# A change to a kernel

A Trainium2 kernel in raw Bass. Each change is traced through the code before it is run; then its result is given, and at the end why.

## The inputs

From the reference program:

~~~python
kernel_name = 'mk_seq_postln_d1_jaxref_r4_5cb9ad'
_drawn_inputs = setup_inputs
def setup_inputs(seed: int=0):
    np.random.seed(seed)
    _w = jnp.asarray
    def _L0_attn_setup():
        import jax, jax.numpy as jnp
        import numpy as np
        B, S, E, H = (2, 512, 256, 16)
        D = E // H
        key = jax.random.key(seed)
        ks = jax.random.split(key, 8)
        hidden_states = jax.random.normal(ks[0], (B, S, E), dtype=jnp.float32)
        Wq = jax.random.normal(ks[1], (E, E), dtype=jnp.float32) * 0.02
        Wk = jax.random.normal(ks[2], (E, E), dtype=jnp.float32) * 0.02
        Wv = jax.random.normal(ks[3], (E, E), dtype=jnp.float32) * 0.02
        bq = jnp.zeros((E,), jnp.float32)
        bk = jnp.zeros((E,), jnp.float32)
        bv = jnp.zeros((E,), jnp.float32)
        eye = jnp.eye(E, dtype=jnp.float32)
        Wfq = eye + jax.random.normal(ks[4], (E, E), dtype=jnp.float32) * 0.02
        Wfk = eye + jax.random.normal(ks[5], (E, E), dtype=jnp.float32) * 0.02
        bfq = jnp.zeros((E,), jnp.float32)
        bfk = jnp.zeros((E,), jnp.float32)
        return dict(hidden_states=hidden_states, Wq=Wq, bq=bq, Wk=Wk, bk=bk, Wv=Wv, bv=bv, Wfq=Wfq, bfq=bfq, Wfk=Wfk, bfk=bfk)
    _L0_attn_in = _L0_attn_setup()
    def _L0_ffn_setup():
        import jax, jax.numpy as jnp
        import numpy as np
        B, S, D, T = (4, 1024, 256, 8)
        key = jax.random.key(seed)
        k1, k2, k3, k4 = jax.random.split(key, 4)
        x = jax.random.normal(k1, (B, S, D), dtype=jnp.float32)
        tile_sigs = jax.random.normal(k2, (T, D), dtype=jnp.float32)
        bound = 1.0 / np.sqrt(D)
        W = jax.random.uniform(k3, (T, D, D), minval=-bound, maxval=bound, dtype=jnp.float32)
        b = jax.random.uniform(k4, (T, D), minval=-bound, maxval=bound, dtype=jnp.float32)
        return {'x': x, 'tile_sigs': tile_sigs, 'W': W, 'b': b}
    _L0_ffn_in = _L0_ffn_setup()
    _d = {'L0_attn_hidden_states': _L0_attn_in['hidden_states'], 'L0_attn_Wq': _L0_attn_in['Wq'], 'L0_attn_bq': _L0_attn_in['bq'], 'L0_attn_Wk': _L0_attn_in['Wk'], 'L0_attn_bk': _L0_attn_in['bk'], 'L0_attn_Wv': _L0_attn_in['Wv'], 'L0_attn_bv': _L0_attn_in['bv'], 'L0_attn_Wfq': _L0_attn_in['Wfq'], 'L0_attn_bfq': _L0_attn_in['bfq'], 'L0_attn_Wfk': _L0_attn_in['Wfk'], 'L0_attn_bfk': _L0_attn_in['bfk'], 'L0_ffn_tile_sigs': _L0_ffn_in['tile_sigs'], 'L0_ffn_W': _L0_ffn_in['W'], 'L0_ffn_b': _L0_ffn_in['b']}
    _x0 = _d['L0_attn_hidden_states']
    _d['L0_attn_hidden_states'] = jax.random.normal(jax.random.fold_in(jax.random.key(seed), 1), (4, 1024, 256), dtype=_x0.dtype)
    del _x0
    return _d
def setup_inputs(seed=0):
    import zlib
    import numpy as np
    out = dict(_drawn_inputs(seed))
    spreads = {'L0_attn_bq': (0.0, 0.8),
     'L0_attn_bk': (0.0, 0.723),
     'L0_attn_bv': (0.0, 0.1),
     'L0_attn_bfq': (0.0, 0.414),
     'L0_attn_bfk': (0.0, 0.8)}
    factors = {'L0_attn_Wq': 3.13, 'L0_attn_Wfq': 3.15}
    for name, (base, spread) in spreads.items():
        noise = np.random.default_rng([zlib.crc32(name.encode()), seed]).standard_normal(out[name].shape)
        drawn = base * np.exp(spread * noise) if base else spread * noise
        out[name] = jnp.asarray(drawn.astype(out[name].dtype))
    for name, factor in factors.items():
        out[name] = (out[name] * factor).astype(out[name].dtype)
    return out
~~~

## The kernel

This version passes the check below. Parts that the changes do not touch are left out, as marked.

~~~python
from contextlib import ExitStack
import concourse.bass as bass
from concourse import mybir
F32 = mybir.dt.float32
F32R = mybir.dt.float32r
F16 = mybir.dt.float16
I32 = mybir.dt.int32
ALU = mybir.AluOpType
ACT = mybir.ActivationFunctionType
AX = mybir.AxisListType.X
P = 128
HEADS = 16
EPS = 1e-5
BATCH = 8
CHUNK = 4
NT = 32
def front_slot(t):
    return 2 * t
def pair_slot(p):
    return 4 * p + 20
def ctx_slot(t):
    return pair_slot(t // 2) + (1 if t % 2 == 0 else 3)
def kv_slot(b):
    return front_slot(BATCH * b + BATCH - 1) + 5
def g_slot(t):
    b = t // BATCH
    return max(front_slot(t) + 3, kv_slot(b - 1) + 2 if b else 0)
GROUP_SIZES = [8, 4, 4, 4, 4, 4, 4]
GROUP_FIRST = [sum(GROUP_SIZES[:g]) for g in range(len(GROUP_SIZES))]
GROUP_MOST = max(GROUP_SIZES)
def group_slot(g):
    return pair_slot((GROUP_FIRST[g] + GROUP_SIZES[g]) // 2 - 1)
CUTS = [16, 24, 28, 32]
ROW_TILES = [8, 8, 4, 19]
PHASE_FIRST = [sum(ROW_TILES[:k]) for k in range(len(CUTS))]
WORD = 8
WORD_FIRST = [sum(-(-c // WORD) for c in ROW_TILES[:k]) for k in range(len(CUTS) + 1)]
EXPERT_TILES = 39
GROUP = 4
CUT_GROUP = [max(g for g in range(len(GROUP_SIZES)) if GROUP_FIRST[g] < c) for c in CUTS]
EARLY_SLOT = 72
PACED = 12
SLOTS = 150
def c_slot(n):
    return EARLY_SLOT + 2 * n if n < PACED else EARLY_SLOT + 2 * PACED + n - PACED
def group_of(n):
    return range(n - n % GROUP, min(n - n % GROUP + GROUP, EXPERT_TILES))
def ends_group(n):
    return n == group_of(n)[-1]
def group_cols(n):
    return slice(group_of(n)[0], group_of(n)[-1] + 1)
NORM_SLOTS = []
for _n in range(EXPERT_TILES):
    _slot = c_slot(group_of(_n)[-1]) + 6 + (_n % GROUP) * (2 if _n < PACED - GROUP else 1)
    NORM_SLOTS.append(max([_slot] + [other + 1 for other in NORM_SLOTS[-1:]]))
def norm_slot(n):
    return NORM_SLOTS[n]
def at(slot_of, count, lag=0):
    out = {}
    for i in range(count):
        out.setdefault(slot_of(i) + lag, []).append(i)
    return out
def build(nc, x, xT, Wq, Wk, WfqT, WfkT, WvT, bq, bk, bv, bfq, bfk, sigsT, W, b, out):
    N, E = x.shape
    X = W.shape[0]
    BATCHES = 4
    assert NT == N // P == BATCHES * BATCH and E == 2 * P
    assert EXPERT_TILES == (N + X * (P - 1)) // P == sum(ROW_TILES)
    for cut, first, count in zip(CUTS[:-1], PHASE_FIRST, ROW_TILES):
        assert first + count <= (cut * P - X * (P - P // P) + X - 1) // P
    HW = E // HEADS
    HH = HEADS // 2
    KVW = P + HH
    ROW = E + 8
    REGION = N + P
    FILL = X * REGION
    WORDS = WORD_FIRST[-1]
    MOST = 24
    PAIRS = NT // 2
    XT_RING, X_RING, E_RING, ET_RING, Y_RING, XS_RING = 4, 16, 4, 11, 8, 8
    rows = nc.dram_tensor("routed_rows", (FILL + P, ROW), F32, kind="Internal").ap()
    with ExitStack() as ctx:
        def sb(name, shape, dt=F32):
            return ctx.enter_context(nc.sbuf_tensor(name, shape, dt))
        def sem(name):
            return ctx.enter_context(nc.semaphore(name))
        def sems(name, n):
            return [sem(f"{name}{i}") for i in range(n)]
# ... lines 89 to 104 left out
        before = sb("before", [P, P], F16)
        ones = sb("ones", [P, P], F16)
        one_col = sb("one_col", [P, 1])
        ones_x = sb("ones_x", [P, X])
# ... lines 109 to 116 left out
        place_value = sb("place_value", [P, WORD])
        filler = sb("filler", [P, ROW])
        neg_s = sb("neg_s", [P, 3, 2, E])
        neg_max = sb("neg_max", [P, 3, 2])
# ... lines 121 to 133 left out
        y = sb("y", [P, Y_RING, E])
        stats = sb("stats", [P, NT, 6])
        mv = sb("mv", [P, NT, 2])
        lnv = sb("lnv", [P, NT])
        rstd = sb("rstd", [P, NT])
        nmr = sb("nmr", [P, NT])
        x1 = sb("x1", [P, NT, ROW])
        x1T = sb("x1T", [P, 2, 2, 2, P])
        best = sb("best", [P, GROUP_MOST])
# ... lines 143 to 145 left out
        at_row = sb("at_row", [P, GROUP_MOST, X])
        row_of = sb("row_of", [P, NT], I32)
        count_i = sb("count_i", [P, X], I32)
        tiles_i = sb("tiles_i", [P, X], I32)
# ... lines 150 to 158 left out
        off_f = sb("off_f", [P, MOST])
        exp_f = sb("exp_f", [P, MOST])
        packed = sb("packed", [P, MOST])
        packed_f = sb("packed_f", [P, MOST // WORD])
        row_tab = sb("row_tab", [P, EXPERT_TILES + WORD], I32)
        expert_tab = sb("expert_tab", [P, WORDS], I32)
        pad_tab = sb("pad_tab", [P, X], I32)
        xs = sb("xs", [P, XS_RING, ROW])
        xs_id = sb("xs_id", [P, EXPERT_TILES], I32)
        xsT = sb("xsT", [P, 4, 2, P])
        yc = sb("yc", [P, Y_RING, E])
        c_stats = sb("c_stats", [P, EXPERT_TILES, 6])
        c_mv = sb("c_mv", [P, EXPERT_TILES, 2])
        c_lnv = sb("c_lnv", [P, EXPERT_TILES])
        c_rstd = sb("c_rstd", [P, EXPERT_TILES])
        c_nmr = sb("c_nmr", [P, EXPERT_TILES])
        o_sb = sb("o_sb", [P, Y_RING, E])
        assert X ** WORD <= 1 << 24
        low = [ctx.enter_context(nc.psum_tensor(f"bank{i}", [P, 512], F32)) for i in range(3)]
        pair_banks = ctx.enter_context(nc.psum_tensor("pair_banks", [P, 2, 512], F32))
        high = [ctx.enter_context(nc.psum_tensor(f"bank{i}", [P, 512], F32)) for i in range(5, 8)]
        bank = low + [pair_banks[:, i, :] for i in range(2)] + high
        fold_ps, fold_row_ps = bank[2][:, :], bank[6][:, 0:E]
        proj_ps = [bank[i][:, :].rearrange("p (k e) -> p k e", k=2) for i in range(2)]
        eT_ps = bank[2][:, 0:E].rearrange("p (c t) -> p c t", c=2)
        ctx_pair = pair_banks[:, :, 0:2 * KVW].rearrange("p t (h e) -> p t h e", h=2)
        x1T_ps = bank[5][:, :].rearrange("p (t c n) -> p t c n", t=2, c=2)
        score_ps = bank[6][:, 0:GROUP_MOST * X].rearrange("p (t e) -> p t e", t=GROUP_MOST)
        rank_ps = bank[6][:, GROUP_MOST * X:2 * GROUP_MOST * X].rearrange("p (t e) -> p t e", t=GROUP_MOST)
        count_ps = bank[6][:, 2 * GROUP_MOST * X:2 * GROUP_MOST * X + X]
        gT_ps = bank[7][:, :].rearrange("p (c e) -> p c e", c=2)
        kv_ps = bank[7][:, 0:E].rearrange("p (h e) -> p h e", h=2)
        ksum_ps = bank[7][:, E:E + 2]
        def f_bank(n):
            return n % 2 if n < PHASE_FIRST[-1] else (0, 1, 3)[n % 3]
        def xsT_bank(n):
            return (2, 7)[n % 2] if n < PHASE_FIRST[-1] else (2, 7, 4)[n % 3]
        def last_in_bank(bank_of, n):
            same = [m for m in range(n) if bank_of(m) == bank_of(n)]
            return same[-1] if same else None
        def f_ps(n):
            return bank[f_bank(n)][:, 0:E]
        def xsT_ps(n):
            return bank[xsT_bank(n)][:, 0:E].rearrange("p (c t) -> p c t", c=2)
        wk_loaded, wq_loaded, wv_loaded = sem("wk_loaded"), sem("wq_loaded"), sem("wv_loaded")
        sigs_loaded, wx_loaded, fill_stored = sem("sigs_loaded"), sem("wx_loaded"), sem("fill_stored")
        ones_ready, consts, consts_v = sem("ones_ready"), sem("consts"), sem("consts_v")
        sign_step, sign_ready, prep, w_ready = sem("sign_step"), sem("sign_ready"), sem("prep"), sem("w_ready")
        b_widened, fold_ready, fold_high, fold_saved = sem("b_widened"), sem("fold_ready"), sem("fold_high"), sem("fold_saved")
        xT_loaded, x_loaded = sems("xT_loaded", 2), sems("x_loaded", X_RING // CHUNK)
        xTs_high, xTs_ready = sem("xTs_high"), sem("xTs_ready")
        proj_ready, neg_ready, exp_ready = sem("proj_ready"), sem("neg_ready"), sem("exp_ready")
        rz_ready, ekn_ready, g_done, esum_ready = sem("rz_ready"), sem("ekn_ready"), sem("g_done"), sem("esum_ready")
        gT_saved, kv_ready, ksum_ready = sem("gT_saved"), sem("kv_ready"), sem("ksum_ready")
        kv_biased, kvd_ready = sem("kv_biased"), sem("kvd_ready")
        eT_ready, eT_saved, ctx_ready = sem("eT_ready"), sem("eT_saved"), sem("ctx_ready")
        rden_ready, ctxn_ready, y_ready = sem("rden_ready"), sem("ctxn_ready"), sem("y_ready")
        stats_ready, mv_ready, lnv_ready = sem("stats_ready"), sem("mv_ready"), sem("lnv_ready")
        rstd_ready, nmr_ready, x1_ready = sem("rstd_ready"), sem("nmr_ready"), sem("x1_ready")
        x1T_ready, x1T_saved, scored = sem("x1T_ready"), sem("x1T_saved"), sem("scored")
        best_ready, is_best_ready, ranked_best = sem("best_ready"), sem("is_best_ready"), sem("ranked_best")
        first_ready, onehot_ready, rank_ready = sem("first_ready"), sem("onehot_ready"), sem("rank_ready")
# ... lines 221 to 223 left out
        row_tab_ready, expert_tab_ready = sem("row_tab_ready"), sem("expert_tab_ready")
        pads_ready, pads_stored = sem("pads_ready"), sem("pads_stored")
        xs_loaded, xs_id_saved = sems("xs_loaded", XS_RING), sem("xs_id_saved")
        xsT_ready, xsT_saved = sem("xsT_ready"), sem("xsT_saved")
# ... lines 228 to 230 left out
        CONSTS = 11 + WORD
        def halves(ap):
            return ap.rearrange("(c p) w -> p c w", c=2)
        def in_all(ap):
            return ap.rearrange("(o w) -> o w", o=1).to_broadcast([P, ap.shape[0]])
        def pair_of(p):
            return slice(2 * p, 2 * p + 2)
        def ring_pair(p, ring):
            return slice(2 * p % ring, 2 * p % ring + 2)
        def esums(t):
            return t // BATCH * (BATCH - 1) + max(t % BATCH, 1)
        def phase_of(cut_list, t):
            return min(k for k, cut in enumerate(cut_list) if t < cut)
        def expert_phase(n):
            return max(k for k, first_n in enumerate(PHASE_FIRST) if first_n <= n)
        def starts_word(n):
            return (n - PHASE_FIRST[expert_phase(n)]) % WORD == 0
        def load_experts(engine, n):
            k = expert_phase(n)
            engine.wait_ge(expert_tab_ready, k + 1)
            w = WORD_FIRST[k] + (n - PHASE_FIRST[k]) // WORD
            return engine.value_load(expert_tab[0:1, w:w + 1], min_val=0, max_val=X ** WORD - 1)
        def expert_columns(word, n):
            bits, i = X.bit_length() - 1, (n - PHASE_FIRST[expert_phase(n)]) % WORD
            return bass.ds(((word >> (bits * i)) & (X - 1)) * E, E)
        def projected(t):
            return t + 2 if t else 1
        splits = at(front_slot, NT, -3)
        fronts, ctxs = at(front_slot, NT), at(ctx_slot, NT)
        pairs = at(pair_slot, PAIRS)
        groups = at(group_slot, len(GROUP_SIZES))
        gs, kvs = at(g_slot, NT), at(kv_slot, BATCHES)
        tiles_c, norms_c = at(c_slot, EXPERT_TILES), at(norm_slot, EXPERT_TILES)
        cut_at = {group_slot(g): k for k, g in enumerate(CUT_GROUP)}
        def scatter_slot(t):
            g = max(g for g in range(len(GROUP_SIZES)) if GROUP_FIRST[g] <= t)
            return group_slot(g) + 15 + t - GROUP_FIRST[g]
        scatters = at(scatter_slot, NT)
        block = ctx.enter_context(nc.Block())
        @block.sync
        def _(sp):
            def load_xT(c):
                if c >= 2:
                    sp.wait_ge(xTs_ready, CHUNK * (c - 1))
                sp.dma_start(xT_sb[:, c % 2, :, :], halves(xT[:, c * CHUNK * P:(c + 1) * CHUNK * P])
                             ).then_inc(xT_loaded[c % 2], 16)
            def load_x(c):
                ring = X_RING // CHUNK
                if c >= ring:
                    sp.wait_ge(y_ready, CHUNK // 2 * (c - ring + 1))
                sp.dma_start(x_sb[:, c % ring * CHUNK:c % ring * CHUNK + CHUNK, :],
                             x[c * CHUNK * P:(c + 1) * CHUNK * P, :].rearrange("(t p) e -> p t e", p=P)
                             ).then_inc(x_loaded[c % ring], 16)
            sp.dma_start(w_raw[:, 0], halves(Wk)).then_inc(wk_loaded, 16)
            sp.dma_start(w_raw[:, 1], halves(WfkT)).then_inc(wk_loaded, 16)
            load_xT(0)
            sp.dma_start(w_raw[:, 2], halves(Wq)).then_inc(wq_loaded, 16)
            sp.dma_start(w_raw[:, 3], halves(WfqT)).then_inc(wq_loaded, 16)
            load_x(0)
            load_xT(1)
            load_x(1)
            sp.dma_start(sigs[:, :, :], halves(sigsT)).then_inc(sigs_loaded, 16)
            sp.dma_start(wvT_sb[:, :, :], halves(WvT)).then_inc(wv_loaded, 16)
            sp.dma_start(bv_row[:, :], in_all(bv)).then_inc(wv_loaded, 16)
            for c in range(2, NT // CHUNK):
                load_xT(c)
                load_x(c)
                if c == 3:
                    for h in range(2):
                        sp.dma_start(w_sb[:, h, :].rearrange("p (x e) -> p x e", x=X),
                                     W[:, h * P:(h + 1) * P, :].rearrange("x p e -> p x e")).then_inc(wx_loaded, 16)
                if c == 4:
                    sp.dma_start(bias_sb[:, :], in_all(b.rearrange("x e -> (x e)"))).then_inc(wx_loaded, 16)
            def first_rows(n, count):
                return nc.values_load_multi_w_load_instructions(
                    row_tab[0:1, n:n + count], engines=[mybir.EngineType.SP], min_val=0, max_val=FILL)[1]
            for k, (first_n, count) in enumerate(zip(PHASE_FIRST, ROW_TILES)):
                last = k == len(CUTS) - 1
                if last:
                    sp.wait_ge(pads_ready, 1)
                    for e in range(X):
                        end = sp.value_load(pad_tab[0:1, e:e + 1], min_val=0, max_val=FILL)
                        sp.dma_start(rows[bass.ds(end, P), :], filler[:, :]).then_inc(pads_stored, 16)
                sp.wait_ge(row_tab_ready, k + 1)
                for n in range(first_n, first_n + count):
                    if n % GROUP == 0:
                        start = first_rows(n, GROUP)
                    if n == first_n:
                        sp.wait_ge(rows_stored[k], 16 * (CUTS[k] - (CUTS[k - 1] if k else 0)))
                        if last:
                            sp.wait_ge(pads_stored, 16 * X)
                            sp.wait_ge(fill_stored, 16)
                    if n >= XS_RING and n % GROUP == 0:
                        sp.wait_ge(xs_id_saved, n // GROUP - XS_RING // GROUP + 1)
                    sp.dma_start(xs[:, n % XS_RING, :], rows[bass.ds(start[n % GROUP], P), :]
                                 ).then_inc(xs_loaded[n % XS_RING], 16)
            for slot in range(Y_RING):
                sp.wait_ge(out_stored[slot], 16 * len(range(slot, EXPERT_TILES, Y_RING)))
        @block.gpsimd
        def _(pool):
            pool.memset(ones[:, :], 1.0).then_inc(ones_ready, 1)
            pool.memset(ident[:, :], 0.0).then_inc(consts, 1)
            pool.memset(head_mask[:, :], 1.0).then_inc(consts, 1)
            pool.memset(before[:, :], 1.0).then_inc(consts, 1)
            pool.memset(eps[:, :], EPS).then_inc(consts, 1)
            pool.memset(one_col[:, :], 1.0).then_inc(consts, 1)
            pool.memset(ones_x[:, :], 1.0).then_inc(consts, 1)
            pool.memset(base[:, X:X + 1], float(FILL // P)).then_inc(consts, 1)
            for i in range(WORD):
                pool.memset(place_value[:, i:i + 1], float(X ** i)).then_inc(consts, 1)
            pool.iota(iota_j[:, :], pattern=[[1, MOST]], base=0, channel_multiplier=0).then_inc(consts, 1)
            pool.iota(iota_i[:, 0:X], pattern=[[-1, X]], base=X, channel_multiplier=0).then_inc(consts, 1)
            pool.iota(iota_i[:, X:2 * X], pattern=[[REGION // P, X]], base=0, channel_multiplier=0).then_inc(consts, 1)
            pool.memset(filler[:, :], 0.0).then_inc(consts, 1)
            pool.wait_ge(consts, CONSTS)
            pool.affine_select(out=ident[:, :], in_=ident[:, :], compare_op=ALU.not_equal, fill=1.0, base=0,
                               pattern=[[-1, P]], channel_multiplier=1).then_inc(consts_v, 1)
            pool.affine_select(out=before[:, :], in_=before[:, :], compare_op=ALU.is_ge, fill=0.0, base=-1,
                               pattern=[[1, P]], channel_multiplier=-1).then_inc(consts_v, 1)
            pool.affine_select(out=head_mask[:, :], in_=head_mask[:, :], compare_op=ALU.is_ge, fill=0.0, base=0,
                               pattern=[[-HW, HH]], channel_multiplier=1).then_inc(consts_v, 1)
            pool.iota(filler[:, E:E + 1].bitcast(I32), pattern=[[0, 1]], base=N,
                      channel_multiplier=0).then_inc(consts_v, 1)
            pool.memset(x1[:, :, E:ROW], 0.0).then_inc(consts_v, 1)
            pool.wait_ge(consts_v, 5)
            pool.affine_select(out=head_mask[:, :], in_=head_mask[:, :], compare_op=ALU.is_ge, fill=0.0,
                               base=HW - 1, pattern=[[HW, HH]], channel_multiplier=-1).then_inc(consts_v, 1)
            pool.iota(x1[:, :, E].bitcast(I32), pattern=[[P, NT]], base=0, channel_multiplier=1).then_inc(consts_v, 1)
            pool.dma_start(rows[FILL:FILL + P, :], filler[:, :]).then_inc(fill_stored, 16)
            last_row, last_token = pool.to_reg(FILL + P - 1), pool.to_reg(N - 1)
            pool.wait_ge(consts_v, 7)
            def expert_weights(c):
                pool.wait_ge(wx_loaded, 48)
                v = w_sb[:, c, :].rearrange("p (x e) -> p x e", x=X)[:, :, c * P:(c + 1) * P]
                pool.tensor_tensor(v, v, ident[:, None, :].to_broadcast([P, X, P]), ALU.add).then_inc(w_ready, 1)
            def sum_keys(t):
                b, k = divmod(t, BATCH)
                if k == 0:
                    return
# ... lines 370 to 378 left out
            def scatter_x1(t):
                g = max(g for g in range(len(GROUP_SIZES)) if GROUP_FIRST[g] <= t)
                pool.wait_ge(row_ready, g + 1)
                pool.wait_ge(x1_ready, t + 1)
                pool.indirect_dma_start(
                    out=rows, out_offset=bass.IndirectOffsetOnAxis(ap=row_of[:, t:t + 1], axis=0),
                    in_=x1[:, t, :], in_offset=None, bounds_check=last_row,
                    oob_is_err=False).then_inc(rows_stored[phase_of(CUTS, t)], 16)
            def scatter_out(n):
                pool.wait_ge(xs_id_saved, n // GROUP + 1)
                pool.wait_ge(f_normed, n + 1)
                pool.indirect_dma_start(
                    out=out, out_offset=bass.IndirectOffsetOnAxis(ap=xs_id[:, n:n + 1], axis=0),
                    in_=o_sb[:, n % Y_RING, :], in_offset=None, bounds_check=last_token,
                    oob_is_err=False).then_inc(out_stored[n % Y_RING], 16)
# ... lines 394 to 403 left out
        def _(act):
# ... lines 405 to 409 left out
            def save_eT(t):
                act.wait_ge(eT_ready, t + 1)
                if t >= ET_RING:
                    act.wait_ge(ctx_ready, t - ET_RING + 1)
                act.copy(eT_sb[:, t % ET_RING], eT_ps).then_inc(eT_saved, 1)
            def scale_keys(t):
                act.wait_ge(rz_ready, t + 1)
                if t >= E_RING:
                    act.wait_ge(g_done, t - E_RING + 1)
                    act.wait_ge(esum_ready, esums(t - E_RING))
                act.activation(ekn[:, t % E_RING, :], ek[:, t % 2, :], ACT.Copy,
                               scale=rz[:, t % 2:t % 2 + 1]).then_inc(ekn_ready, 1)
            def deviations(p):
                act.wait_ge(mv_ready, p + 1)
                act.activation(lnv[:, pair_of(p)], mv[:, pair_of(p), 1], ACT.Ln, bias=eps[:, 0:1]).then_inc(lnv_ready, 1)
                act.wait_ge(lnv_ready, p + 1)
                act.activation(rstd[:, pair_of(p)], lnv[:, pair_of(p)], ACT.Exp, scale=-0.5).then_inc(rstd_ready, 1)
            def save_x1T(p):
                act.wait_ge(x1T_ready, p + 1)
                if p >= 2:
                    act.wait_ge(scored, p - 1)
                act.copy(x1T[:, p % 2], x1T_ps).then_inc(x1T_saved, 1)
            def save_gT(b):
                act.wait_ge(g_done, BATCH * (b + 1))
                if b:
                    act.wait_ge(kv_ready, b)
                act.copy(gT_sb[:, :, :], gT_ps).then_inc(gT_saved, 1)
            def normalise(t):
                act.wait_ge(nmr_ready, t // 2 + 1)
                act.activation(x1[:, t, 0:E], y[:, t % Y_RING, :], ACT.Identity, scale=rstd[:, t:t + 1],
                               bias=nmr[:, t:t + 1]).then_inc(x1_ready, 1)
            def key_exponents(t):
                act.wait_ge(neg_ready, 2 * t + 1)
                act.activation(ek[:, t % 2, :], neg_s[:, t % 3, 0, :], ACT.Exp, scale=-1.0,
                               bias=neg_max[:, t % 3, 0:1], accum_out=zsum[:, t % 2:t % 2 + 1]).then_inc(exp_ready, 1)
            def query_exponents(t):
                act.wait_ge(neg_ready, 2 * t + 2)
                if t >= E_RING:
                    act.wait_ge(eT_ready, t - E_RING + 1)
                act.activation(eq[:, t % E_RING, :], neg_s[:, t % 3, 1, :], ACT.Exp, scale=-1.0,
                               bias=neg_max[:, t % 3, 1:2]).then_inc(exp_ready, 1)
            def save_xsT(n):
                act.wait_ge(xsT_ready, n + 1)
                if n >= 4:
                    act.wait_ge(f_ready, n - 3)
                act.copy(xsT[:, n % 4], xsT_ps(n)).then_inc(xsT_saved, 1)
                if ends_group(n):
                    first_n, last_n = group_of(n)[0], group_of(n)[-1]
                    act.copy(xs_id[:, group_cols(n)],
                             xs[:, first_n % XS_RING:last_n % XS_RING + 1, E].bitcast(I32)).then_inc(xs_id_saved, 1)
            def expert_deviations(n):
                cols = group_cols(n)
                act.wait_ge(f_mv, n // GROUP + 1)
                act.activation(c_lnv[:, cols], c_mv[:, cols, 1], ACT.Ln, bias=eps[:, 0:1]).then_inc(f_lnv, 1)
                act.wait_ge(f_lnv, n // GROUP + 1)
                act.activation(c_rstd[:, cols], c_lnv[:, cols], ACT.Exp, scale=-0.5).then_inc(f_rstd, 1)
            def normalise_expert(n):
                slot = n % Y_RING
                act.wait_ge(f_nmr, n // GROUP + 1)
                if n >= Y_RING:
                    act.wait_ge(out_stored[slot], 16 * (n // Y_RING))
                act.activation(o_sb[:, slot, :], yc[:, slot, :], ACT.Identity, scale=c_rstd[:, n:n + 1],
                               bias=c_nmr[:, n:n + 1]).then_inc(f_normed, 1)
# ... lines 473 to 498 left out
        def _(dve):
            def widen(i, loaded):
                dve.wait_ge(loaded, 64)
                dve.tensor_copy(b_wide[:, i], b_col[:, i, :, None].to_broadcast([P, 2, P])).then_inc(b_widened, 1)
            def save_fold(i, row):
                wc = wkq[:, :, :, i, :]
                fold = fold_ps.rearrange("p (c f) -> p c f", c=2)
                dve.wait_ge(fold_ready, 2 * i + 1)
                dve.tensor_copy(wc[:, 0], fold).then_inc(fold_high, 1)
                dve.wait_ge(fold_high, i + 1)
                dve.tensor_tensor(wc[:, 1], fold, wc[:, 0], ALU.subtract).then_inc(fold_saved, 1)
                dve.wait_ge(fold_ready, 2 * i + 2)
                dve.tensor_tensor(row[:, :], fold_row_ps, bf_row[:, i], ALU.add).then_inc(fold_saved, 1)
            def signs():
                dve.wait_ge(sigs_loaded, 16)
                dve.tensor_scalar(sign_neg[:, :, :], sigs[:, :, :], 0.0, None, ALU.is_lt).then_inc(sign_step, 1)
                dve.wait_ge(sign_step, 1)
                dve.scalar_tensor_tensor(out=sign[:, :, :].rearrange("p c x -> p (c x)"),
                                         in0=sigs[:, :, :].rearrange("p c x -> p (c x)"), scalar=0.0,
                                         in1=sign_neg[:, :, :].rearrange("p c x -> p (c x)"), op0=ALU.is_gt,
                                         op1=ALU.subtract).then_inc(sign_ready, 1)
            def tables_start():
                dve.tensor_copy(falling[:, :, :], iota_i[:, None, 0:X].to_broadcast([P, GROUP_MOST, X])).then_inc(prep, 1)
                dve.tensor_copy(onehot[:, 0, 0, :], iota_i[:, X:2 * X]).then_inc(prep, 1)
                dve.tensor_copy(taken[:, :], iota_i[:, X:2 * X]).then_inc(prep, 1)
                dve.tensor_copy(j_f[:, :], iota_j[:, :]).then_inc(prep, 1)
            def split(t):
                part = xT_sb[:, t // CHUNK % 2, :, t % CHUNK * P:(t % CHUNK + 1) * P]
                if t % CHUNK == 0:
                    dve.wait_ge(xT_loaded[t // CHUNK % 2], 16 * (t // CHUNK // 2 + 1))
                if t >= XT_RING:
                    dve.wait_ge(proj_ready, t - XT_RING + 2)
                dve.tensor_copy(xTs[:, t % XT_RING, 0], part).then_inc(xTs_high, 1)
                dve.wait_ge(xTs_high, t + 1)
                dve.tensor_tensor(xTs[:, t % XT_RING, 1], part, xTs[:, t % XT_RING, 0],
                                  ALU.subtract).then_inc(xTs_ready, 1)
            def maximum(t, i):
                dve.wait_ge(proj_ready, projected(t) + (1 if i and not t else 0))
                if t >= 3:
                    dve.wait_ge(exp_ready, 2 * (t - 3) + 2)
                dve.tensor_tensor_reduce(neg_s[:, t % 3, i, :], proj_ps[t % 2][:, i, :], (bk_row, bq_row)[i][:, :],
                                         -1.0, 3.0e38, ALU.add, ALU.min,
                                         neg_max[:, t % 3, i:i + 1]).then_inc(neg_ready, 1)
            def key_scale(t):
                dve.wait_ge(exp_ready, 2 * t + 1)
                if t >= 2:
                    dve.wait_ge(ekn_ready, t - 1)
                dve.reciprocal(rz[:, t % 2:t % 2 + 1], zsum[:, t % 2:t % 2 + 1]).then_inc(rz_ready, 1)
            def key_values(b):
                dve.wait_ge(kv_ready, b + 1)
                if b >= 2:
                    dve.wait_ge(ctx_ready, BATCH * (b - 1))
                if b == 0:
                    dve.wait_ge(wv_loaded, 32)
# ... lines 553 to 566 left out
            def denominators(p):
                dve.wait_ge(ctx_ready, 2 * p + 2)
                dve.reciprocal(rden[:, p % 2], ctx_pair[:, :, :, P:KVW]).then_inc(rden_ready, 1)
            def divide(p):
                dve.wait_ge(rden_ready, p + 1)
                dve.tensor_tensor(ctxn[:, p % 2].rearrange("p t (h w) -> p (t h) w", w=HW),
                                  ctx_pair[:, :, :, 0:P],
                                  rden[:, p % 2].rearrange("p t c h -> p (t c h)")[:, :, None]
                                  .to_broadcast([P, 2 * HEADS, HW]), ALU.mult).then_inc(ctxn_ready, 1)
            def add_tokens(p):
                dve.wait_ge(ctxn_ready, p + 1)
                if 2 * p >= Y_RING:
                    dve.wait_ge(x1_ready, 2 * p + 2 - Y_RING)
                dve.tensor_tensor(y[:, ring_pair(p, Y_RING), :], ctxn[:, p % 2], x_sb[:, ring_pair(p, X_RING), :],
                                  ALU.add).then_inc(y_ready, 1)
            def statistics(t):
                dve.wait_ge(y_ready, t // 2 + 1)
                dve.bn_stats(stats[:, t, :], y[:, t % Y_RING, :]).then_inc(stats_ready, 1)
            def moments(p):
                dve.wait_ge(stats_ready, 2 * p + 2)
                dve.bn_aggr(mv[:, 2 * p, :], stats[:, 2 * p, :])
                dve.bn_aggr(mv[:, 2 * p + 1, :], stats[:, 2 * p + 1, :]).then_inc(mv_ready, 1)
            def shifts(p):
                dve.wait_ge(rstd_ready, p + 1)
                dve.scalar_tensor_tensor(out=nmr[:, pair_of(p)], in0=mv[:, pair_of(p), 0], scalar=-1.0,
                                         in1=rstd[:, pair_of(p)], op0=ALU.mult, op1=ALU.mult).then_inc(nmr_ready, 1)
# ... lines 593 to 628 left out
            def step(instruction):
                table_steps[0] += 1
                instruction.then_inc(table_step, 1)
            def stepped():
                dve.wait_ge(table_step, table_steps[0])
            def tables(k):
                J, first_n, last = ROW_TILES[k], PHASE_FIRST[k], k == len(CUTS) - 1
                words = -(-J // WORD)
                whole = words * WORD
                dve.wait_ge(count_ready, k + 1)
                if last:
                    dve.tensor_copy(pad_tab[:, :], count_ps).then_inc(pads_ready, 1)
                step(dve.tensor_scalar(count_i[:, :], count_ps, float(P - 1 if last else 0), None, ALU.add))
                yield
# ... lines 643 to 656 left out
                step(dve.tensor_tensor(base[:, 0:X], tiles_f[:, :], tile_end[:, :], ALU.subtract))
                step(dve.tensor_tensor(past[:, 0:whole, :], j_f[:, 0:whole, None].to_broadcast([P, whole, X]),
                                       tile_end[:, None, :].to_broadcast([P, whole, X]), ALU.is_ge))
                yield
                stepped()
# ... lines 662 to 664 left out
                step(dve.tensor_tensor(skipped[:, 0:whole, :], past[:, 0:whole, :],
                                       skip[:, None, :].to_broadcast([P, whole, X]), ALU.mult))
                yield
                stepped()
# ... lines 669 to 674 left out
                stepped()
                dve.tensor_scalar(row_tab[:, first_n:first_n + whole], off_f[:, 0:whole], float(P), float(FILL),
                                  ALU.mult, ALU.min).then_inc(row_tab_ready, 1)
                step(dve.tensor_reduce(exp_f[:, 0:whole], past[:, 0:whole, :], AX, ALU.add))
                yield
                stepped()
                step(dve.scalar_tensor_tensor(out=packed[:, 0:whole].rearrange("p (k i) -> p k i", i=WORD),
                                              in0=exp_f[:, 0:whole].rearrange("p (k i) -> p k i", i=WORD),
                                              scalar=float(X - 1),
                                              in1=place_value[:, None, :].to_broadcast([P, words, WORD]),
                                              op0=ALU.min, op1=ALU.mult))
                yield
# ... lines 687 to 703 left out
            def add_bias(n, word):
                dve.wait_ge(f_ready, n + 1)
                if n >= Y_RING:
                    dve.wait_ge(f_normed, n - Y_RING + 1)
                dve.tensor_tensor(yc[:, n % Y_RING, :], f_ps(n), bias_sb[:, expert_columns(word, n)],
                                  ALU.add).then_inc(f_biased, 1)
            def expert_shifts(n):
                cols = group_cols(n)
                dve.wait_ge(f_rstd, n // GROUP + 1)
                dve.scalar_tensor_tensor(out=c_nmr[:, cols], in0=c_mv[:, cols, 0], scalar=-1.0,
                                         in1=c_rstd[:, cols], op0=ALU.mult, op1=ALU.mult).then_inc(f_nmr, 1)
            def expert_statistics(n):
                dve.wait_ge(f_biased, n + 1)
                dve.bn_stats(c_stats[:, n, :], yc[:, n % Y_RING, :]).then_inc(f_stats, 1)
            def expert_moments(n):
                for i in group_of(n):
                    dve.wait_ge(f_stats, i + 1)
                    last = dve.bn_aggr(c_mv[:, i, :], c_stats[:, i, :])
                last.then_inc(f_mv, 1)
# ... lines 723 to 731 left out
            dve.wait_ge(fold_saved, 4)
            routing, table, word = iter(()), iter(()), None
            for S in range(SLOTS):
                for g in groups.get(S - 12, ()):
# ... lines 736 to 738 left out
                if S - 16 in cut_at:
                    table = tables(cut_at[S - 16])
                for t in fronts.get(S - 1, ()):
                    key_scale(t)
# ... lines 743 to 749 left out
                next(routing, None)
                next(table, None)
                for t in splits.get(S, ()):
                    if t >= 2:
# ... lines 754 to 759 left out
                for p in pairs.get(S - 6, ()):
                    statistics(2 * p)
                    statistics(2 * p + 1)
                next(table, None)
                next(routing, None)
                for t in fronts.get(S, ()):
# ... lines 766 to 769 left out
                for p in pairs.get(S - 6, ()):
                    moments(p)
                next(table, None)
                if S == 1:
                    signs()
                    tables_start()
                if S - 16 == group_slot(CUT_GROUP[-1]):
                    for _ in table:
                        pass
                for n in tiles_c.get(S - 3, ()):
                    if starts_word(n):
                        word = load_experts(dve, n)
                    add_bias(n, word)
                for n in tiles_c.get(S - 4, ()):
                    expert_statistics(n)
                    if ends_group(n):
                        expert_moments(n)
                for n in tiles_c.get(S - 5, ()):
                    if ends_group(n):
                        expert_shifts(n)
        @block.tensor
        def _(pe):
            def fold(i, loaded):
                pe.wait_ge(loaded, 64)
                for c in range(2):
                    for m in range(2):
                        last = pe.matmul(fold_ps[:, c * E:(c + 1) * E], w_raw[:, 2 * i, m, c * P:(c + 1) * P],
                                         w_raw[:, 2 * i + 1, m, :], start=(m == 0), stop=(m == 1))
                last.then_inc(fold_ready, 1)
                pe.wait_ge(b_widened, i + 1)
                for m in range(2):
                    last = pe.matmul(fold_row_ps, b_wide[:, i, m, :], w_raw[:, 2 * i + 1, m, :],
                                     start=(m == 0), stop=(m == 1))
                last.then_inc(fold_ready, 1)
            def keep_warm(count):
                for _ in range(count):
                    pe.matmul(bank[2][:, :], ones[:, :], ones[:, None, :].to_broadcast([P, 4, P]),
                              start=True, stop=True)
            def project(t, part):
                pe.wait_ge(xTs_ready, t + 1)
                if t >= 2:
                    pe.wait_ge(neg_ready, 2 * (t - 2) + 2)
                for xi, wi in ((0, 0), (0, 1), (1, 0)):
                    for c in range(2):
                        last = pe.matmul(proj_ps[t % 2][:, part, :], xTs[:, t % XT_RING, xi, c, :],
                                         wkq[:, wi, c, part, :], start=(xi + wi + c == 0), stop=((xi, c) == (1, 1)))
                last.then_inc(proj_ready, 1)
            def key_products(t):
                b, k = divmod(t, BATCH)
                if t % CHUNK == 0:
                    ring = X_RING // CHUNK
                    pe.wait_ge(x_loaded[t // CHUNK % ring], 16 * (t // CHUNK // ring + 1))
                if k == 0 and b:
                    pe.wait_ge(gT_saved, b)
                    pe.wait_ge(kv_biased, 2 * b)
                pe.wait_ge(ekn_ready, t + 1)
                for c in range(2):
                    last = pe.matmul(gT_ps[:, c, :], x_sb[:, t % X_RING, c * P:(c + 1) * P], ekn[:, t % E_RING, :],
                                     start=(k == 0 and c == 0), stop=(k == BATCH - 1), skip_group_check=True)
                last.then_inc(g_done, 1)
            def key_values(b):
                pe.wait_ge(gT_saved, b + 1)
                if b == 0:
                    pe.wait_ge(wv_loaded, 32)
                for h in range(2):
                    for c in range(2):
                        pe.matmul(kv_ps[:, h, :], gT_sb[:, c, h * P:(h + 1) * P], wvT_sb[:, c, h * P:(h + 1) * P],
                                  start=(c == 0), stop=(c == 1))
                pe.wait_ge(esum_ready, (b + 1) * (BATCH - 1))
                for h in range(2):
                    last = pe.matmul(ksum_ps[:, h:h + 1], esum[:, b % 2, h * P:(h + 1) * P], one_col[:, :],
                                     start=True, stop=True)
                last.then_inc(kv_ready, 1)
            def query_transposes(t):
                pe.wait_ge(exp_ready, 2 * t + 2)
                if t:
                    pe.wait_ge(eT_saved, t)
                for c in range(2):
                    last = pe.transpose(eT_ps[:, c, :], eq[:, t % E_RING, c * P:(c + 1) * P], ident[:, :])
                last.then_inc(eT_ready, 1)
            def contexts(t):
                pe.wait_ge(eT_saved, t + 1)
                if t >= 2:
                    pe.wait_ge(ctxn_ready, t // 2)
                if t % BATCH == 0:
                    pe.wait_ge(kvd_ready, 3 * (t // BATCH + 1))
                for h in range(2):
                    last = pe.matmul(ctx_pair[:, t % 2, h, :], eT_sb[:, t % ET_RING, h, :],
                                     kvd[:, t // BATCH % 2, h, :], start=True, stop=True)
                last.then_inc(ctx_ready, 1)
            def token_transposes(p):
                pe.wait_ge(x1_ready, 2 * p + 2)
                if p:
                    pe.wait_ge(x1T_saved, p)
                for t in range(2):
                    for c in range(2):
                        last = pe.transpose(x1T_ps[:, t, c, :], x1[:, 2 * p + t, c * P:(c + 1) * P], ident[:, :])
                last.then_inc(x1T_ready, 1)
            def scores(p):
                g = max(g for g in range(len(GROUP_SIZES)) if GROUP_FIRST[g] <= 2 * p)
                pe.wait_ge(x1T_saved, p + 1)
                if p == 0:
                    pe.wait_ge(sign_ready, 1)
                if g:
                    pe.wait_ge(at_row_ready, g)
                counted = len([k for k in range(len(CUTS)) if group_slot(CUT_GROUP[k]) + 15 < pair_slot(p) + 11])
                if counted:
                    pe.wait_ge(count_read, counted)
# ... lines 878 to 882 left out
            def ranks(g):
# ... lines 884 to 891 left out
                for i in range(size - 1):
                    pe.matmul(rank_ps[:, i + 1:size, :], ones[:, :],
                              hot[:, 1 + i:2 + i, :].to_broadcast([P, size - 1 - i, X]), start=False, stop=False)
                pe.matmul(rank_ps[:, 0:size, :], ones[:, :], hot[:, 0:1, :].to_broadcast([P, size, X]),
                          start=False, stop=True).then_inc(rank_ready, 1)
            def counts(k):
                g = CUT_GROUP[k]
                pe.wait_ge(carry_ready, g + 1)
                pe.wait_ge(at_row_ready, g + 1)
                pe.matmul(count_ps, ones[:, :], onehot[:, 1 - g % 2, 0, :], start=True, stop=True
                          ).then_inc(count_ready, 1)
            def expert_transposes(n):
                pe.wait_ge(xs_loaded[n % XS_RING], 16 * (n // XS_RING + 1))
                m = last_in_bank(xsT_bank, n)
                if m is not None:
                    pe.wait_ge(xsT_saved, m + 1)
                elif xsT_bank(n) == 7:
                    pe.wait_ge(kv_biased, 2 * BATCHES)
                elif xsT_bank(n) == 2:
                    pe.wait_ge(eT_saved, NT)
                else:
                    pe.wait_ge(ctxn_ready, PAIRS)
                for c in range(2):
                    last = pe.transpose(xsT_ps(n)[:, c, :], xs[:, n % XS_RING, c * P:(c + 1) * P], ident[:, :])
                last.then_inc(xsT_ready, 1)
            def expert_products(n, word):
                pe.wait_ge(xsT_saved, n + 1)
                m = last_in_bank(f_bank, n)
                if m is not None:
                    pe.wait_ge(f_biased, m + 1)
                elif f_bank(n) < 2:
                    pe.wait_ge(neg_ready, 2 * NT)
                else:
                    pe.wait_ge(ctxn_ready, PAIRS)
                for c in range(2):
                    last = pe.matmul(f_ps(n), xsT[:, n % 4, c, :], w_sb[:, c, expert_columns(word, n)],
                                     start=(c == 0), stop=(c == 1))
                last.then_inc(f_ready, 1)
            pe.wait_ge(ones_ready, 1)
            keep_warm(9)
            fold(0, wk_loaded)
            pe.wait_ge(fold_saved, 1)
            project(0, 0)
            pe.wait_ge(fold_saved, 2)
            fold(1, wq_loaded)
            pe.wait_ge(fold_saved, 4)
            pe.wait_ge(neg_ready, 1)
            project(0, 1)
            pe.wait_ge(consts_v, 7)
            word = None
            for S in range(SLOTS):
                for t in fronts.get(S, ()):
                    if t:
                        project(t, slice(0, 2))
                for t in gs.get(S, ()):
                    key_products(t)
                for t in fronts.get(S - 3, ()):
                    query_transposes(t)
                for t in ctxs.get(S, ()):
                    contexts(t)
                for p in pairs.get(S - 9, ()):
                    token_transposes(p)
                for p in pairs.get(S - 11, ()):
                    scores(p)
                for b in kvs.get(S, ()):
                    key_values(b)
                for g in groups.get(S - 13, ()):
                    ranks(g)
                if S - 15 in cut_at:
                    counts(cut_at[S - 15])
                for n in tiles_c.get(S, ()):
                    if n == 0:
                        pe.wait_ge(w_ready, 2)
                    expert_transposes(n)
                for n in tiles_c.get(S - 2, ()):
                    if starts_word(n):
                        word = load_experts(pe, n)
                    expert_products(n, word)
def kernel(**inputs):
    import numpy as np
    import concourse.bacc as bacc
    from concourse.bass_utils import run_bass_kernel_spmd
    a = {k.split("_", 2)[2]: np.asarray(v) for k, v in inputs.items()}
    B, S, E = a["hidden_states"].shape
    flat = a["hidden_states"].reshape(B * S, E)
    laid = {
        "x": flat, "xT": flat.T,
        "Wq": a["Wq"], "Wk": a["Wk"],
        "WfqT": a["Wfq"].T, "WfkT": a["Wfk"].T,
        "WvT": a["Wv"].T,
        "bq": a["bq"].reshape(2, P).T, "bk": a["bk"].reshape(2, P).T, "bv": a["bv"], "bfq": a["bfq"], "bfk": a["bfk"],
        "sigsT": a["tile_sigs"].T, "W": a["W"], "b": a["b"],
    }
    laid = {k: np.ascontiguousarray(v) for k, v in laid.items()}
    nc = bacc.Bacc("TRN2", target_bir_lowering=False, num_devices=1)
    aps = {k: nc.dram_tensor(f"in_{k}", v.shape, mybir.dt.from_np(v.dtype), kind="ExternalInput").ap()
           for k, v in laid.items()}
    out = nc.dram_tensor("out", (B * S, E), F32, kind="ExternalOutput").ap()
    build(nc, out=out, **aps)
    r = run_bass_kernel_spmd(nc, [{f"in_{k}": v for k, v in laid.items()}], core_ids=[0])
    return r.results[0]["out"].reshape(B, S, E)
~~~

## The check

Each version is built for the chip and then run in the instruction-level simulator with its race detector on. The run must end, and the outputs must be finite and agree with the reference within bounds. A version can fail by a data race, a semaphore race, a deadlock, NaN or inf, wrong values, a read of memory that it has not written, or a refusal by the build. The simulator fills memory that was never written with NaN and refuses most reads of bytes that still belong to an earlier tile.

## Change 1, to the kernel above

~~~diff
--- before.py
+++ after.py
@@ -186,6 +186,7 @@
         score_ps = bank[6][:, 0:GROUP_MOST * X].rearrange("p (t e) -> p t e", t=GROUP_MOST)
         rank_ps = bank[6][:, GROUP_MOST * X:2 * GROUP_MOST * X].rearrange("p (t e) -> p t e", t=GROUP_MOST)
         count_ps = bank[6][:, 2 * GROUP_MOST * X:2 * GROUP_MOST * X + X]
+        spare_ps = bank[6][:, 256:512]
         gT_ps = bank[7][:, :].rearrange("p (c e) -> p c e", c=2)
         kv_ps = bank[7][:, 0:E].rearrange("p (h e) -> p h e", h=2)
         ksum_ps = bank[7][:, E:E + 2]
@@ -301,20 +302,20 @@
                                      W[:, h * P:(h + 1) * P, :].rearrange("x p e -> p x e")).then_inc(wx_loaded, 16)
                 if c == 4:
                     sp.dma_start(bias_sb[:, :], in_all(b.rearrange("x e -> (x e)"))).then_inc(wx_loaded, 16)
-            def first_rows(n, count):
+            def loaded_rows(table, i, count):
                 return nc.values_load_multi_w_load_instructions(
-                    row_tab[0:1, n:n + count], engines=[mybir.EngineType.SP], min_val=0, max_val=FILL)[1]
+                    table[0:1, i:i + count], engines=[mybir.EngineType.SP], min_val=0, max_val=FILL)[1]
             for k, (first_n, count) in enumerate(zip(PHASE_FIRST, ROW_TILES)):
                 last = k == len(CUTS) - 1
                 if last:
                     sp.wait_ge(pads_ready, 1)
-                    for e in range(X):
-                        end = sp.value_load(pad_tab[0:1, e:e + 1], min_val=0, max_val=FILL)
-                        sp.dma_start(rows[bass.ds(end, P), :], filler[:, :]).then_inc(pads_stored, 16)
+                    for e in range(0, X, GROUP):
+                        for end in loaded_rows(pad_tab, e, GROUP):
+                            sp.dma_start(rows[bass.ds(end, P), :], filler[:, :]).then_inc(pads_stored, 16)
                 sp.wait_ge(row_tab_ready, k + 1)
                 for n in range(first_n, first_n + count):
                     if n % GROUP == 0:
-                        start = first_rows(n, GROUP)
+                        start = loaded_rows(row_tab, n, GROUP)
                     if n == first_n:
                         sp.wait_ge(rows_stored[k], 16 * (CUTS[k] - (CUTS[k - 1] if k else 0)))
                         if last:
@@ -801,9 +802,9 @@
                     last = pe.matmul(fold_row_ps, b_wide[:, i, m, :], w_raw[:, 2 * i + 1, m, :],
                                      start=(m == 0), stop=(m == 1))
                 last.then_inc(fold_ready, 1)
-            def keep_warm(count):
+            def keep_warm(count, into):
                 for _ in range(count):
-                    pe.matmul(bank[2][:, :], ones[:, :], ones[:, None, :].to_broadcast([P, 4, P]),
+                    pe.matmul(into, ones[:, :], ones[:, None, :].to_broadcast([P, into.shape[1] // P, P]),
                               start=True, stop=True)
             def project(t, part):
                 pe.wait_ge(xTs_ready, t + 1)
@@ -928,7 +929,7 @@
                                      start=(c == 0), stop=(c == 1))
                 last.then_inc(f_ready, 1)
             pe.wait_ge(ones_ready, 1)
-            keep_warm(9)
+            keep_warm(9, bank[2][:, :])
             fold(0, wk_loaded)
             pe.wait_ge(fold_saved, 1)
             project(0, 0)
@@ -948,6 +949,8 @@
                 for t in fronts.get(S - 3, ()):
                     query_transposes(t)
                 for t in ctxs.get(S, ()):
+                    if t == NT - BATCH:
+                        keep_warm(16, spare_ps)
                     contexts(t)
                 for p in pairs.get(S - 9, ()):
                     token_transposes(p)
@@ -962,8 +965,12 @@
                 for n in tiles_c.get(S, ()):
                     if n == 0:
                         pe.wait_ge(w_ready, 2)
+                    if n == PHASE_FIRST[-1]:
+                        keep_warm(16, spare_ps)
                     expert_transposes(n)
                 for n in tiles_c.get(S - 2, ()):
+                    if S - 16 == group_slot(CUT_GROUP[-1]):
+                        keep_warm(12, spare_ps)
                     if starts_word(n):
                         word = load_experts(pe, n)
                     expert_products(n, word)
~~~

### Trace

1. The hunks.
 - `spare_ps = bank[6][:, 256:512]`: a new name on PSUM bank 6.
 - `first_rows` becomes `loaded_rows(table, i, count)`, and the pad stores read `pad_tab` four at a time. This touches SP registers and `pads_stored`.
 - `keep_warm(count, into)`: the output becomes an argument, and the broadcast follows its width.
 - The first call still writes bank 2.
 - `keep_warm(16, spare_ps)` before `contexts(24)`.
 - `keep_warm(16, spare_ps)` before `expert_transposes(20)`.
 - `keep_warm(12, spare_ps)` in the products loop when `S - 16 == group_slot(CUT_GROUP[-1])`.

2. Bytes of `spare_ps`. With X = 8 and GROUP_MOST = 8, `score_ps` holds columns 0:64, `rank_ps` 64:128, `count_ps` 128:136, and `fold_row_ps` 0:256. Columns 256:512 belong to nobody, so no value is overwritten. All of these share one 2 KiB bank and all four quadrants, however.

3. Pad loads. `range(0, 8, 4)` gives e = 0 and 4, so `pad_tab[0:1, 0:4]` and `[0:1, 4:8]` are read within width X = 8. Each yields 4 ends, so 8 stores raise `pads_stored` by 128, and the reader waits for `16 * X` = 128. `sp.wait_ge(pads_ready, 1)` still stands before the first load, and `pads_ready` is raised by the copy that writes all of `pad_tab`. Are older `start` registers still needed afterwards? The last phase begins at n = 20, and 20 % 4 == 0 reloads `start`. The bounds 0 and FILL are unchanged. This hunk holds.

4. Row loads. Phases start at 0, 8, 16 and 20, all multiples of 4. The last load, n = 36, reads columns 36:40 of a table 47 wide. It is the same access as before under a new name.

5. Operands of `keep_warm`. `into.shape[1] // P` is 4 for bank 2, as before, and 2 for `spare_ps`. That gives a moving operand of [128, 2, 128] fp16 and 256 fp32 output columns, within one bank. `ones` is covered by `pe.wait_ge(ones_ready, 1)`. The matmuls are legal.

6. Does `start=True` damage an open accumulation? It clears the written bits of the whole bank, on every quadrant that the matmul writes, here all four. Matmuls keep program order, so only a group open across the call could suffer. The printed `counts` opens and closes in one matmul. The printed tail of `ranks` ends with `stop=True` within one call. The matmuls of `scores` and the head of `ranks` are left out. No printed group spans a call, so nothing here shows lost sums.

7. The remaining question is who reads bank 6 while these matmuls write it. The Trainium skill's PSUM page states that a TensorE write and a VectorE read in one bank and quadrant at the same time collide even at disjoint columns, and that the guard must be by bank. Other code follows this: `pe.wait_ge(neg_ready, 1)` stands before `project(0, 1)`, although part 1 shares no column with the part 0 being read.

8. Site one, by slots. `ctx_slot(24)` = pair_slot(12) + 1 = 69. `scores(p)` runs at 4p + 31, so `scores(9)` is at slot 67 and `scores(10)` at 71. Group 3 holds tiles 16 to 19 (pairs 8 and 9), with group_slot(3) = 56. Its ranks come at 69, later in the slot than the contexts. The DVE starts work on that group under `groups.get(S - 12)`, slot 68.

9. What does PE wait for between `scores(9)` and the 16 matmuls? Slot 67 ends with `key_values(3)` (kv_slot(3) = 67), which waits on `gT_saved` and `esum_ready`. Slot 68 has no front, context, pair or group for PE. In slot 69 fronts are over (last 62), gs are over (last 65), and the query transposes are over (last 65). `keep_warm` comes before the waits of `contexts(24)`. The wait `at_row_ready, g` that protects bank 6 sits in `scores`, and for group 3's routing it is first made at slot 71. The score reads by the DVE are therefore not ordered against this write. The routing instructions themselves are left out, so the exact read is inferred from the waits.

10. Site three, where the readers are printed. group_slot(6) = 80, so the condition holds at S = 96. `tiles_c.get(94)` is n = 11, since 72 + 22 = 94, so the call runs once. `counts(3)` is issued at S = 95 and raises `count_ready` to 4.

11. The DVE begins `tables(3)` at S = 96: `dve.wait_ge(count_ready, k + 1)`, then `dve.tensor_copy(pad_tab[:, :], count_ps)`, then the `tensor_scalar` into `count_i` from `count_ps`. Both read bank 6.

12. PE between `counts(3)` and the call: at S = 95 the products slot looks up 93, which is odd and below 96, so it has none. At S = 96 `expert_transposes(12)` waits on `xs_loaded[4]` and `xsT_saved`. xsT_bank(12) = 2 and the last tile there is 10, so that wait is 11. These are raised by DMA and ScalarE and say nothing of `count_ps`. The `count_read` wait lies only in `scores`, whose last call was slot 91, before `counts(3)`. Then 12 matmuls write bank 6. No wait orders them after the two DVE reads.

13. Could the reads be forced earlier some other way? The DVE reads need `count_ready` 4, raised by the matmul just issued. A later DVE signal would have to come back to PE. The next ones PE takes, `f_biased` in `expert_products(11)` and later, stand after the call. The pair is unordered on the printed lines.

14. Site two. c_slot(20) = 104. The last products before it are n = 17 at slot 103, which waits `f_biased` 16, raised by `add_bias(15)`. The DVE issues that at slot 102, behind `for _ in table: pass` at slot 96, in a strict FIFO. Count reads precede it, so this call is safe.

15. Weighing. Pad loading, shapes, bounds and values hold, and no wait was added, so a deadlock has no source. Two of three `spare_ps` calls write bank 6 with nothing ordering them against VectorE reads of that bank: first at slot 69 (reader partly unseen), then at slot 96 with both reads printed. Bytes are disjoint, so values would stay right; the failure expected is a reported PSUM bank conflict. The doubt left is whether the detector works by bank or only by bytes.

Verdict before the run: it fails with a data race (chance of passing: 17 in 100).

### Result

The version failed with a data race.

~~~text
PsumBankConflict: PSUM bank conflict (core 0): DVE READ(bank6) and the earlier PE WRITE(bank6) both use PSUM bank 6, partitions 0-31, and nothing orders them: the earlier instruction is PE instruction #535 and engine DVE is only synchronized with PE instructions through #519.
Prior Instruction I-4483 :  PE Matmult out=[dt.float32@bank6_set+256:[[512, 128], [1, 256]]] in=[dt.float16@ones_set:[[128, 128], [0, 2], [1, 128]], dt.float16@ones_set:[[128, 128], [1, 128]]] start_tensor_calc=True stop_tensor_calc=True tile_size=(128, 128) tile_position=(0, 0) 
Current Instruction I-2685 : DVE TensorReduce wait:S[scored]>=10 out=[dt.float32@best_set:[[8, 128], [1, 4]]] in=[dt.float32@bank6_set:[[512, 128], [8, 4], [1, 8]]] op=AluOpType.max axis=AxisListType.X  update:S[best_ready]++1
~~~

## Trying a fix

Step 9 found this fault: PE #535, writing bank6 from +256, is a warm matmul at slot 69, unordered with the DVE max awaiting `scored` 10. Step 12 found the same at slot 96. All three calls need a bank whose readers PE has already awaited; bank 5 supplies that.

~~~diff
--- before.py
+++ after.py
@@ -187,5 +187,5 @@
         rank_ps = bank[6][:, GROUP_MOST * X:2 * GROUP_MOST * X].rearrange("p (t e) -> p t e", t=GROUP_MOST)
         count_ps = bank[6][:, 2 * GROUP_MOST * X:2 * GROUP_MOST * X + X]
-        spare_ps = bank[6][:, 256:512]
+        spare_ps = bank[5][:, 256:512]
         gT_ps = bank[7][:, :].rearrange("p (c e) -> p c e", c=2)
         kv_ps = bank[7][:, 0:E].rearrange("p (h e) -> p h e", h=2)
~~~

At slot 69, `scores(9)` has waited for `x1T_saved` 10, so every issued `x1T_ps` is copied; `token_transposes(10)` follows the warm matmuls and rewrites all columns before ScalarE reads them. At slots 96 and 104, `scores(15)` has waited for 16, and no expert tile uses bank 5. No wait is added, so no deadlock. The remaining risk is a left-out bank 5 reader, which looks unlikely, or another fault the first one hid. Chance of passing: 93 in 100.

The patched version passed the check.

The run confirms that the version with all three warm-up calls in bank 5 passes; it was not run on a chip. The patch cures the fault: the calls keep their places and counts, and no wait is added. The calls at slots 96 and 104 were not tested alone. That no left-out line reads bank 5 was a guess when forecast; the run reported no such conflict.

## Why change 1 failed

The deciding rule is in the Trainium skill's PSUM page: two engines must be kept apart by bank and quadrant, not by address. In the original kernel the added matmuls did not exist. There the next PE write to bank 6 after `scores(9)` is in `ranks(3)`, at slot 69, and the waits of `ranks` are in the left-out lines. The wait on `at_row_ready` 4 comes after that, in `scores(10)` at slot 71.

A chip would be exposed too: an overlap raises `PSUM_COLLISION`, and colliding reads can return wrong data. Whether the two overlap in a given run is not shown.

The trace in hindsight. The forecast of a data race was right. Steps 7 to 9 decided it. One clause is too strong: step 15 says that disjoint bytes keep the values right. No bytes are overwritten, but by the Trainium skill's PSUM page a colliding read on the chip can return wrong data even at disjoint columns. Step 9 inferred the score read, since the routing lines are left out; the message bears it out. Step 6 rested partly on unseen `ranks` and `scores` lines. The doubt in step 15, whether the checker goes by bank or by bytes, is settled: by bank. The second race, at slot 96, was not run to a report; the patched version does not have it, since that call writes bank 5 after the `x1T_saved` wait of `scores(15)`. Step 14's finding that its site two, the call at slot 104, is safe in bank 6 was not run alone either.

To carry over. When filler matmuls are put into unused columns of a shared PSUM bank, list every other engine's read or write of that bank in the quadrants the matmuls write, and for each find the wait that orders it before them or after them.
